# Graph neighbour-mean update with layer norm and slice attention over nodes

A Trainium2 kernel in raw Bass, and a series of changes to it. Each change is traced through the code, then its result is given.

The kernel runs in stages, each with its own buffers and one block for each engine it uses. The first stage loads weights and edges and sorts the edges if they are unsorted. The second gathers node rows for 98 chunks of 128 edges, averages them and scatters products into `nbr`; the third passes 196 pairs of node tiles through two layer norms, a softmax over slices and the slice sums in `bank[6]` and `bank[7]`; later stages compute attention over the slice tokens and the output. The loops over chunks, pairs and groups are software-pipelined by `run_steps`, which unrolls a first turn, runs a hardware loop and then drains. Semaphores that count pairs, chunks or groups order the engines, and small rings of slots are reused once the counts show that their last reader is done.

## The inputs

The reference program's inputs, by name, type and shape:

~~~text
x: float32 [50000, 256]
src: int32 [12500]
dst: int32 [12500]
L0_gnn_W: float32 [512, 256]
L0_gnn_b: float32 [256]
L0_ffn_W_fx: float32 [256, 512]
L0_ffn_b_fx: float32 [512]
L0_ffn_W_x: float32 [256, 512]
L0_ffn_b_x: float32 [512]
L0_ffn_W_slice: float32 [64, 64]
L0_ffn_b_slice: float32 [64]
L0_ffn_W_q: float32 [64, 64]
L0_ffn_W_k: float32 [64, 64]
L0_ffn_W_v: float32 [64, 64]
L0_ffn_W_out: float32 [512, 256]
L0_ffn_b_out: float32 [256]
L0_ffn_temperature: float32 [1, 8, 1, 1]
~~~

## The kernel

This version passes the check below. Parts that the changes do not touch are left out, as marked.

~~~python
from contextlib import ExitStack
import concourse.bass as bass
from concourse import mybir
F32 = mybir.dt.float32
F32R = mybir.dt.float32r
BF16 = mybir.dt.bfloat16
I32 = mybir.dt.int32
ALU = mybir.AluOpType
ACT = mybir.ActivationFunctionType
AX = mybir.AxisListType.X
P = 128
D = 256
NODES = 50000
EDGES = 12500
HEADS, HD, SLICES = 8, 64, 64
HG = HEADS * SLICES
KC = D // P
HC = HG // P
TILES = 4
GROUP = P * TILES
GROUPS = -(-NODES // GROUP)
LAST_ROWS = (NODES - (GROUPS - 1) * GROUP) // TILES
assert (NODES - (GROUPS - 1) * GROUP) % TILES == 0
PAIRS = GROUPS * 2
CHUNKS = -(-EDGES // P)
SLOTS = CHUNKS * P
TAIL_EDGES = EDGES - (CHUNKS - 1) * P
NO_NODE = 1 << 17
SKIP = 1 << 20
LN_EPS = 1e-5
NORM_EPS = 1e-12
SCALE = HD ** -0.5
def at_least(engine, sem, value):
    if not isinstance(value, int) or value > 0:
        engine.wait_ge(sem, value)
def run_steps(engine, items, lag, unroll, peel, step):
    full = items // unroll
    for s in range(peel * unroll):
        step(s // unroll, s % unroll)
    with engine.Fori(peel, full) as turn:
        for j in range(unroll):
            step(turn, j)
    for s in range(full * unroll, items + lag):
        step(s // unroll, s % unroll)
def inside(n, total):
    return not isinstance(n, int) or 0 <= n < total
def row(view, n):
    return view[bass.ds(n, 1)].rearrange("a p d -> (a p) d")
def build(nc, x, src, dst, gW, gb, W_fx, b_fx, W_x, b_x, W_slice, b_slice, W_q, W_k, W_v, W_out, b_out,
          temperature, out):
    with ExitStack() as ctx:
        def sb(name, shape, dt=F32, stack=ctx):
            return stack.enter_context(nc.sbuf_tensor(name, shape, dt))
        def sem(name):
            return ctx.enter_context(nc.semaphore(name))
        gated = {nc.gpsimd: sem("pool_gates"), nc.vector: sem("vector_gates")}
        def gate(engine):
            engine.sem_inc(gated[engine], 1)
        ctx.enter_context(nc.allow_non_contiguous_dma("broadcast rows of the small weights"))
        bank = [ctx.enter_context(nc.psum_tensor(f"bank{i}", [P, 512], F32)) for i in range(8)]
        e_src = nc.dram_tensor("e_src", (SLOTS, 1), I32).ap()
        e_dst = nc.dram_tensor("e_dst", (SLOTS + P, 1), I32).ap()
        nbr = nc.dram_tensor("nbr", (GROUPS * GROUP, D), F32).ap()
        x1_s = nc.dram_tensor("x1_s", (GROUPS * GROUP, D), F32).ap()
        wT_s = nc.dram_tensor("wT_s", (PAIRS, P, 2 * HG), F32).ap()
# ... lines 66 to 77 left out
        CH = sb("CH", [P, KC, HG], F32R)
        CL = sb("CL", [P, KC, HG], F32R)
# ... lines 80 to 93 left out
        with ExitStack() as stage:
            PIECE = SLOTS // 4
# ... lines 96 to 165 left out
            def _(sp):
# ... lines 167 to 180 left out
                by_chunk = e_dst[0:SLOTS].rearrange("(c i) a -> c (i a)", i=P)
                sp.dma_start(by_chunk, dst_r[:, :]).then_inc(kept, 16)
                sp.dma_start(e_src.rearrange("(c i) a -> c (i a)", i=P), src_r[:, :]).then_inc(kept, 16)
                sp.dma_start(e_dst[SLOTS:SLOTS + P - TAIL_EDGES].rearrange("(c i) a -> c (i a)", c=1),
                             dst_r[CHUNKS - 1:CHUNKS, TAIL_EDGES:P]).then_inc(kept, 16)
                sp.wait_ge(order_done, 1)
                sp.wait_ge(raw_ready, 1)
                sp.dma_start(dst_r[:, :], by_chunk).then_inc(again, 16)
                sp.dma_start(nxt_r[:, :], e_dst[1:SLOTS + 1].rearrange("(c i) a -> c (i a)", i=P)).then_inc(again, 16)
                sp.dma_start(src_r[:, :], e_src.rearrange("(c i) a -> c (i a)", i=P)).then_inc(again, 16)
                sp.wait_ge(again, 3 * 16)
            @block.scalar
            def _(act):
                act.dma_start(ws[:, :], W_slice).then_inc(small, 16)
                act.dma_start(bxT[:, :], b_x.rearrange("(h d) -> d h", d=HD)).then_inc(small, 16)
                act.dma_start(bs[:, :], b_slice.partition_broadcast(P)).then_inc(small, 16)
                act.dma_start(tinv[:, :], temperature.rearrange("a h b c -> (a h b c)").partition_broadcast(P)).then_inc(small, 16)
                act.dma_start(bz_f[:, :], gb.partition_broadcast(P)).then_inc(small, 16)
                act.dma_start(bo_f[:, :], b_out.partition_broadcast(P)).then_inc(small, 16)
                act.dma_start(WfxA[:, 0, :], W_fx[0:P]).then_inc(small, 16)
                act.dma_start(WfxA[0:P - 1, 1, :], W_fx[P + 1:D]).then_inc(small, 16)
                act.dma_start(WfxA[P - 1:P, 1, :], b_fx.rearrange("(a n) -> a n", a=1)).then_inc(small, 16)
                act.dma_start(wfx_mid[:, :], W_fx[P:P + 1].rearrange("a n -> (a n)").partition_broadcast(P)).then_inc(small, 16)
                act.dma_start(wq[:, :], W_q).then_inc(small, 16)
                act.dma_start(wk[:, :], W_k).then_inc(small, 16)
                act.dma_start(wv[:, :], W_v).then_inc(small, 16)
                act.dma_start(wo[:, :, :], W_out.rearrange("(h d) n -> d h n", d=HD)).then_inc(small, 16)
                for q in range(4):
                    act.wait_ge(wx_turned, q + 1)
                    act.activation(wxT[:, 2 * q:2 * q + 2, :].rearrange("d h c -> d (h c)"), bank[q][0:HD, :],
                                   ACT.Copy).then_inc(wx_copied, 1)
                act.wait_ge(fx_sub, 2)
                act.dma_start(WfxA[P - 1:P, 1, :], b_fx.rearrange("(a n) -> a n", a=1)).then_inc(bfx_in, 16)
                act.wait_ge(small, 14 * 16)
                act.wait_ge(bfx_in, 16)
            @block.gpsimd
            def _(pool):
                pool.memset(dst_r[:, :], NO_NODE).then_inc(filled, 1)
                pool.memset(nxt_r[:, :], NO_NODE).then_inc(filled, 1)
                pool.memset(src_r[:, :], 0).then_inc(filled, 1)
                pool.memset(ident[:, :], 0.0).then_inc(consts, 1)
                pool.memset(pick_last[:, :], 0.0).then_inc(consts, 1)
                pool.memset(last_row[:, :], 0.0).then_inc(consts, 1)
                pool.memset(ones_bf[:, :], 1.0).then_inc(consts, 1)
                pool.memset(minus_half[:, :], -0.5).then_inc(consts, 1)
                pool.wait_ge(consts, 5)
                pool.affine_select(out=ident[:, :], in_=ident[:, :], compare_op=ALU.not_equal, fill=1.0,
                                   base=0, pattern=[[-1, P]], channel_multiplier=1).then_inc(selected, 1)
# ... lines 229 to 235 left out
                with pool.If(unsorted > 0):
                    pool.iota(before[:, :], [[1, PIECE]], base=0, channel_multiplier=0,
                              allow_small_or_imprecise_dtypes=True).then_inc(fall_iota, 1)
                    for q in range(4):
                        pool.iota(edge_id[:, q, :], [[P, CHUNKS]], base=-q * PIECE, channel_multiplier=1,
                                  allow_small_or_imprecise_dtypes=True).then_inc(fall_iota, 1)
                    for q in range(4):
                        pool.dma_start(all_i[:, :], e_dst[q * PIECE:(q + 1) * PIECE].rearrange("n a -> (n a)").partition_broadcast(P)).then_inc(all_in, 16)
                        pool.wait_ge(ranked, q + 1)
                    pool.memset(spare[:, :], 0.0).then_inc(chunks_scattered, 1)
                    with pool.Fori(0, CHUNKS) as c:
                        pool.wait_ge(ranked, c + 5)
                        gate(pool)
                        pool.indirect_dma_start(e_dst[0:SLOTS, :], bass.IndirectOffsetOnAxis(ap=rank_i[:, 0:1], axis=0),
                                                moved[:, 0:1], None).then_inc(scattered, 16)
                        pool.indirect_dma_start(e_src, bass.IndirectOffsetOnAxis(ap=rank_i[:, 0:1], axis=0),
                                                moved[:, 1:2], None).then_inc(scattered, 16)
                        pool.wait_ge(scattered, c * 32 + 32)
                        gate(pool)
                        pool.memset(spare[:, :], 0.0).then_inc(chunks_scattered, 1)
                pool.memset(spare[:, :], 0.0).then_inc(order_done, 1)
            @block.vector
            def _(v):
                done = [0]
                def then(instruction):
# ... lines 261 to 272 left out
                v.wait_ge(raw_turned, 1)
                v.tensor_copy(raw[:, 0, :], bank[4][:, 0:CHUNKS]).then_inc(raw_ready, 1)
                then(v.tensor_copy(raw[:, 1, :], bank[4][:, P:P + CHUNKS]))
                v.wait_ge(flag_ready, 1)
                unsorted = v.value_load(flag[0:1, 0:1], min_val=0, max_val=1)
                with v.If(unsorted > 0):
                    for q in range(4):
                        v.wait_ge(all_in, 16 * (q + 1))
                        v.tensor_copy(all_f[:, q, :], all_i[:, :]).then_inc(ranked, 1)
                    v.wait_ge(fall_iota, 5)
                    v.wait_ge(ranked, 4)
                    with v.Fori(0, CHUNKS) as c:
                        for q in range(4):
                            v.tensor_scalar(place[:, :], before[:, :], edge_id[:, q, bass.ds(c, 1)], -0.5,
                                            ALU.is_lt, ALU.mult).then_inc(counted, 1)
                            v.wait_ge(counted, c * 13 + 3 * q + 1)
                            v.tensor_tensor(place[:, :], place[:, :], all_f[:, q, :], ALU.add).then_inc(counted, 1)
# ... lines 290 to 330 left out
                for k in range(KC):
                    v.tensor_tensor(WfxA[:, k, :], WfxA[:, k, :], wfx_mid[:, :], ALU.subtract).then_inc(fx_sub, 1)
                v.wait_ge(again, 3 * 16)
                v.tensor_copy(rows_f[:, 0, :], dst_r[:, :])
# ... lines 335 to 372 left out
        with ExitStack() as stage:
# ... lines 374 to 412 left out
            U = 8
            block = stage.enter_context(nc.Block())
            @block.sync
            def _(sp):
                sp.wait_ge(zero_set, 1)
                assert GROUPS % 7 == 0
                for q in range(GROUPS // 7):
                    sp.dma_start(nbr_g[7 * q:7 * q + 7].rearrange("g p d -> p g d"),
                                 zeros[:, :].rearrange("p (g d) -> p g d", g=7)).then_inc(zeroed, 16)
                sp.wait_ge(zeroed, 16 * (GROUPS // 7))
                for i in range(4):
                    sp.wait_ge(scattered_rows[i], 16 * len(range(i, CHUNKS, 4)))
            @block.gpsimd
            def _(pool):
                pool.memset(xe[:, :, D:D + 1], 1.0).then_inc(ones_set, 1)
                pool.memset(xe[:, :, D + 1:D + 2], 0.0).then_inc(ones_set, 1)
                def step(turn, j):
                    n = turn * U + j
                    if inside(n, CHUNKS):
                        at_least(pool, xe_ready, n - 3)
                        pool.wait_ge(indexed, n + 1)
                        gate(pool)
                        pool.indirect_dma_start(xg[:, j % 4, :], None, x,
                                                bass.IndirectOffsetOnAxis(ap=g_idx[:, j % 4:j % 4 + 1], axis=0)
                                                ).then_inc(gathered[j % 4], 16)
                    n = turn * U + j - 2
                    if inside(n, CHUNKS):
                        r = (j - 2) % 4
                        pool.wait_ge(e_eps, n + 1)
                        pool.tensor_tensor(e_rstd[:, r:r + 1], e_var[:, r:r + 1], minus_half[:, 0:1],
                                           ALU.pow).then_inc(e_pow, 1)
                    n = turn * U + j - 8
                    if inside(n, CHUNKS):
                        r = j % 4
                        pool.wait_ge(zeroed, 16 * (GROUPS // 7))
                        pool.wait_ge(targeted, n + 1)
                        pool.wait_ge(product_ready, n + 1)
                        gate(pool)
                        pool.indirect_dma_start(nbr, bass.IndirectOffsetOnAxis(ap=s_idx[:, r:r + 1], axis=0),
                                                product[:, r, :], None, bounds_check=NODES - 1,
                                                oob_is_err=False).then_inc(scattered_rows[r], 16)
                run_steps(pool, CHUNKS, 8, U, 1, step)
            @block.vector
            def _(v):
                v.memset(zeros[:, :], 0.0).then_inc(zero_set, 1)
                def step(turn, j):
                    n = turn * U + j
                    if inside(n, CHUNKS):
                        r = j % 4
                        at_least(v, gathered[r], (turn * 2 + j // 4) * 16)
                        gate(v)
                        v.tensor_copy(key[:, j:j + 1], key_col[:, bass.ds(n, 1)])
                        v.tensor_copy(g_idx[:, r:r + 1], src_i[:, bass.ds(n, 1)]).then_inc(indexed, 1)
                    n = turn * U + j - 2
                    if inside(n, CHUNKS):
                        r = (j - 2) % 4
                        v.wait_ge(gathered[r], (turn * 2 + (j - 2) // 4) * 16 + 16)
                        v.bn_stats(e_bn[:, r, :], xg[:, r, :]).then_inc(e_stats, 1)
                        v.wait_ge(e_stats, n + 1)
                        gate(v)
                        v.bn_aggr(e_mv[:, r, :], e_bn[:, r, :]).then_inc(e_aggr, 1)
                        v.wait_ge(e_aggr, n + 1)
                        v.tensor_scalar(e_var[:, r:r + 1], e_mv[:, r, 1:2], LN_EPS, None, ALU.add).then_inc(e_eps, 1)
                    n = turn * U + j - 3
                    if inside(n, CHUNKS):
                        r, m = (j - 3) % 4, (j - 3) % 2
                        v.wait_ge(spread, n + 1)
                        at_least(v, summed, n - 1)
                        if not (isinstance(n, int) and n == 0):
                            v.tensor_scalar(carried[:, m, :], bank[m][:, 0:P], key[:, (j - 4) % 8:(j - 4) % 8 + 1],
                                            last_row[:, 0:1], ALU.is_equal, ALU.mult)
# ... lines 484 to 486 left out
                        v.tensor_scalar(xe[:, r, 0:D], xg[:, r, :], e_mv[:, r, 0:1], e_rstd[:, r:r + 1],
                                        ALU.subtract, ALU.mult).then_inc(xe_ready, 1)
                    n = turn * U + j - 5
                    if inside(n, CHUNKS):
# ... lines 491 to 495 left out
                        v.tensor_scalar(mean[:, m, :], total[:, r, 0:D], r_count[:, m:m + 1], None,
                                        ALU.mult).then_inc(mean_ready, 1)
                    n = turn * U + j - 7
                    if inside(n, CHUNKS):
# ... lines 500 to 505 left out
            def _(pe):
                pe.wait_ge(ones_set, 2)
                def step(turn, j):
                    n = turn * U + j - 2
                    if inside(n, CHUNKS):
# ... lines 511 to 513 left out
                        pe.matmul(bank[(j - 2) % 2][:, 0:P], key[:, r:r + 1].to_broadcast([P, P]), ident[:, :],
                                  start=True, stop=True).then_inc(spread, 1)
                    n = turn * U + j - 4
                    if inside(n, CHUNKS):
# ... lines 518 to 547 left out
            def _(act):
                def step(turn, j):
                    n = turn * U + j - 4
                    if inside(n, CHUNKS):
                        r, m = (j - 4) % 4, (j - 4) % 2
                        at_least(act, mean_ready, n - 3)
                        act.wait_ge(summed, n + 1)
                        act.activation(total[:, r, :], bank[2 + m][:, 0:D + 2], ACT.Copy).then_inc(total_ready, 1)
                    n = turn * U + j - 6
                    if inside(n, CHUNKS):
                        m = (j - 6) % 2
                        at_least(act, multiplied, n - 1)
                        act.wait_ge(mean_turned, n + 1)
                        act.activation(meanT[:, m, :], bank[4 + m][:, 0:D], ACT.Copy).then_inc(meanT_ready, 1)
                    n = turn * U + j - 7
                    if inside(n, CHUNKS):
                        r, m = (j - 7) % 4, (j - 7) % 2
                        at_least(act, scattered_rows[r], (turn * 2 + (j - 7) // 4) * 16)
                        act.wait_ge(multiplied, n + 1)
                        act.activation(product[:, r, :], bank[6 + m][:, 0:D], ACT.Copy).then_inc(product_ready, 1)
                run_steps(act, CHUNKS, 8, U, 1, step)
        with ExitStack() as stage:
            xs = sb("xs", [P, 4, TILES, D], stack=stage)
            ns = sb("ns", [P, 4, TILES, D], stack=stage)
            bn1 = sb("bn1", [P, 2, 2, 6], stack=stage)
            mv1 = sb("mv1", [P, 2, 2, 2], stack=stage)
            var1 = sb("var1", [P, 2, 2], stack=stage)
            rstd1 = sb("rstd1", [P, 2, 2], stack=stage)
            xn = sb("xn", [P, 2, 2, D], stack=stage)
            xnTH = sb("xnTH", [P, 2, 2 * D], F32R, stack=stage)
            xnTL = sb("xnTL", [P, 2, 2 * D], F32R, stack=stage)
            z = sb("z", [P, 2, 2 * D], stack=stage)
            relu = sb("relu", [P, 2, 2 * D], stack=stage)
            square = sb("square", [P, 2, 2 * D], stack=stage)
            norm2 = sb("norm2", [P, 2, 2], stack=stage)
            norm2c = sb("norm2c", [P, 2, 2], stack=stage)
            inv = sb("inv", [P, 2, 2], stack=stage)
            x1 = sb("x1", [P, 4, TILES, D], stack=stage)
            bn2 = sb("bn2", [P, 2, 2, 6], stack=stage)
            mv2 = sb("mv2", [P, 2, 2, 2], stack=stage)
            var2 = sb("var2", [P, 2, 2], stack=stage)
            rstd2 = sb("rstd2", [P, 2, 2], stack=stage)
            y = sb("y", [P, 8, 2, D + 1], stack=stage)
            yTH = sb("yTH", [P, 2, 2 * D], F32R, stack=stage)
            yTL = sb("yTL", [P, 2, 2 * D], F32R, stack=stage)
            top = sb("top", [P, 2, 2 * HEADS], stack=stage)
            e = sb("e", [P, 2, 2 * HG], stack=stage)
            esum = sb("esum", [P, 2, 2 * HEADS], stack=stage)
            erec = sb("erec", [P, 2, 2 * HEADS], stack=stage)
            w = sb("w", [P, 2, 2 * HG], stack=stage)
            wT = sb("wT", [P, 4, 2 * HG], stack=stage)
            zero_bf = sb("zero_bf", [P, P], BF16, stack=stage)
            x_in = [sem(f"x_in{i}") for i in range(4)]
            x1_out = [sem(f"x1_out{i}") for i in range(4)]
            wT_out = [sem(f"wT_out{i}") for i in range(4)]
            ones_y = sem("y_ones_set")
            stats1 = sem("stats1")
            aggr1 = sem("aggr1")
            var1_ready = sem("var1_ready")
            rstd1_ready = sem("rstd1_ready")
            xn_ready = sem("xn_ready")
            xn_turned = sem("xn_turned")
            xnTH_ready = sem("xnTH_ready")
            xnTL_ready = sem("xnTL_ready")
# ... lines 612 to 636 left out
            BX, BY, BZ, BL, BW, BS = 0, 1, 2, 3, 5, 6
            U = 8
            LAG = 8
            block = stage.enter_context(nc.Block())
            def heads(ap):
                return ap.rearrange("p (h g) -> p h g", g=SLICES)
            @block.sync
            def _(sp):
                def step(turn, j):
                    g = turn * U + j
                    if inside(g, GROUPS):
                        r = j % 4
                        at_least(sp, x1_ready, 2 * g - 6)
                        if isinstance(g, int) and g == GROUPS - 1:
                            sp.dma_start(xs[0:LAST_ROWS, r].rearrange("p j d -> p (j d)"), x_last).then_inc(x_in[r], 16)
                        else:
                            sp.dma_start(xs[:, r].rearrange("p j d -> p (j d)"), row(x_g, g)).then_inc(x_in[r], 16)
                        sp.dma_start(ns[:, r].rearrange("p j d -> p (j d)"), row(nbr_g, g)).then_inc(x_in[r], 16)
                    g = turn * U + j - 3
                    if inside(g, GROUPS):
                        r = (j - 3) % 4
                        sp.wait_ge(x1_ready, 2 * g + 2)
                        sp.dma_start(row(x1_g, g), x1[:, r].rearrange("p j d -> p (j d)")).then_inc(x1_out[r], 16)
                    for t in range(2):
                        n = (turn * U + j - 6) * 2 + t
                        if inside(n, PAIRS):
                            r = ((j - 6) * 2 + t) % 4
                            sp.wait_ge(wT_ready, 2 * n + 2)
                            sp.dma_start(row(wT_s, n), wT[:, r, :]).then_inc(wT_out[r], 16)
                run_steps(sp, GROUPS, 6, U, 1, step)
                for i in range(4):
                    sp.wait_ge(x1_out[i], 16 * len(range(i, GROUPS, 4)))
                    sp.wait_ge(wT_out[i], 16 * len(range(i, PAIRS, 4)))
            @block.gpsimd
            def _(pool):
                pool.memset(y[:, :, :, D:D + 1], 1.0).then_inc(ones_y, 1)
                pool.memset(zero_bf[:, :], 0.0).then_inc(ones_y, 1)
                def step(turn, j):
                    n = turn * U + j
                    if inside(n, PAIRS):
                        r, gslot, t0 = j % 2, (j // 2) % 4, (j % 2) * 2
                        pool.wait_ge(var1_ready, n + 1)
                        pool.tensor_tensor(rstd1[:, r, :], var1[:, r, :], minus_half[:, 0:2],
                                           ALU.pow).then_inc(rstd1_ready, 1)
                        at_least(pool, xn_turned, n - 1)
                        pool.wait_ge(rstd1_ready, n + 1)
                        gate(pool)
                        for t in range(2):
                            last = pool.tensor_scalar(xn[:, r, t, :], xs[:, gslot, t0 + t, :], mv1[:, r, t, 0:1],
                                                      rstd1[:, r, t:t + 1], ALU.subtract, ALU.mult)
                        last.then_inc(xn_ready, 1)
                    n = turn * U + j - 4
                    if inside(n, PAIRS):
                        r, gslot, t0 = j % 2, ((j - 4) // 2) % 4, (j % 2) * 2
                        pool.wait_ge(var2_ready, n + 1)
                        pool.tensor_tensor(rstd2[:, r, :], var2[:, r, :], minus_half[:, 0:2],
                                           ALU.pow).then_inc(rstd2_ready, 1)
                        pool.wait_ge(rstd2_ready, n + 1)
                        gate(pool)
                        for t in range(2):
                            last = pool.tensor_scalar(y[:, (j - 4) % 8, t, 0:D], x1[:, gslot, t0 + t, :],
                                                      mv2[:, r, t, 0:1], rstd2[:, r, t:t + 1],
                                                      ALU.subtract, ALU.mult)
                        last.then_inc(y_ready, 1)
                    n = turn * U + j - 7
                    if inside(n, PAIRS):
                        r = (j - 7) % 2
                        at_least(pool, sums_in, n - 1)
                        pool.wait_ge(erec_ready, n + 1)
                        pool.tensor_tensor(heads(w[:, r, :]), heads(e[:, r, :]),
                                           erec[:, r, :].unsqueeze(2).to_broadcast([P, 2 * HEADS, SLICES]),
                                           ALU.mult).then_inc(w_ready, 1)
                    n = turn * U + j - 2
                    if inside(n, PAIRS):
# ... lines 711 to 716 left out
            def _(v):
                def step(turn, j):
                    n = turn * U + j - 7
                    if inside(n, PAIRS):
                        r = (j - 7) % 2
                        v.wait_ge(exp_ready, n + 1)
                        v.reduce_sum(esum[:, r, :], heads(e[:, r, :]), AX).then_inc(esum_ready, 1)
                        v.wait_ge(esum_ready, n + 1)
                        v.reciprocal(erec[:, r, :], esum[:, r, :]).then_inc(erec_ready, 1)
                    n = turn * U + j - 1
                    if inside(n, PAIRS):
                        r = (j - 1) % 2
                        at_least(v, z_done, n - 1)
                        v.wait_ge(xnTH_ready, n + 1)
                        v.tensor_tensor(xnTL[:, r, :], bank[BX][:, :], xnTH[:, r, :].bitcast(F32),
                                        ALU.subtract).then_inc(xnTL_ready, 1)
                    n = turn * U + j - 5
                    if inside(n, PAIRS):
# ... lines 735 to 737 left out
                        v.tensor_tensor(yTL[:, r, :], bank[BY][:, :], yTH[:, r, :].bitcast(F32),
                                        ALU.subtract).then_inc(yTL_ready, 1)
                    n = turn * U + j - 3
                    if inside(n, PAIRS):
                        r, gslot, t0 = (j - 3) % 2, ((j - 3) // 2) % 4, ((j - 3) % 2) * 2
                        v.wait_ge(inv_ready, n + 1)
                        if (j - 3) % 2 == 0:
                            at_least(v, x1_out[gslot], (turn + (j - 3) // 8) * 16)
                        for t in range(2):
                            last = v.scalar_tensor_tensor(x1[:, gslot, t0 + t, :], relu[:, r, t * D:(t + 1) * D],
                                                          inv[:, r, t:t + 1], xs[:, gslot, t0 + t, :],
                                                          ALU.mult, ALU.add)
                        last.then_inc(x1_ready, 1)
                        v.wait_ge(x1_ready, n + 1)
                        for t in range(2):
                            last = v.bn_stats(bn2[:, r, t, :], x1[:, gslot, t0 + t, :])
                        last.then_inc(stats2, 1)
                        at_least(v, y_ready, n - 1)
                        v.wait_ge(stats2, n + 1)
                        gate(v)
                        for t in range(2):
                            last = v.bn_aggr(mv2[:, r, t, :], bn2[:, r, t, :])
                        last.then_inc(aggr2, 1)
                        v.wait_ge(aggr2, n + 1)
                        v.tensor_scalar(var2[:, r, :], mv2[:, r, :, 1], LN_EPS, None, ALU.add).then_inc(var2_ready, 1)
                    n = turn * U + j
                    if inside(n, PAIRS):
                        r, gslot, t0 = j % 2, (j // 2) % 4, (j % 2) * 2
                        v.wait_ge(x_in[gslot], turn * 32 + 32)
                        for t in range(2):
                            last = v.bn_stats(bn1[:, r, t, :], xs[:, gslot, t0 + t, :])
                        last.then_inc(stats1, 1)
                        at_least(v, xn_ready, n - 1)
                        v.wait_ge(stats1, n + 1)
                        gate(v)
                        for t in range(2):
                            last = v.bn_aggr(mv1[:, r, t, :], bn1[:, r, t, :])
                        last.then_inc(aggr1, 1)
                        v.wait_ge(aggr1, n + 1)
                        v.tensor_scalar(var1[:, r, :], mv1[:, r, :, 1], LN_EPS, None, ALU.add).then_inc(var1_ready, 1)
                    n = turn * U + j - 2
                    if inside(n, PAIRS):
                        r, gslot, t0 = j % 2, ((j - 2) // 2) % 4, (j % 2) * 2
                        at_least(v, relu_ready, n - 1)
                        v.wait_ge(z_done, n + 1)
                        v.tensor_tensor(z[:, r, :], bank[BZ][:, :],
                                        ns[:, gslot, t0:t0 + 2, :].rearrange("p t d -> p (t d)"),
                                        ALU.add).then_inc(z_ready, 1)
                    n = turn * U + j - 6
                    if inside(n, PAIRS):
                        r = (j - 6) % 2
                        at_least(v, w_ready, n - 1)
                        for t in range(2):
                            v.wait_ge(logits_done, 2 * n + t + 1)
                            v.reduce_max(top[:, r, t * HEADS:(t + 1) * HEADS], heads(bank[BL + t][:, :]),
                                         AX).then_inc(top_ready, 1)
                            v.wait_ge(top_ready, 2 * n + t + 1)
                            v.tensor_tensor(heads(e[:, r, t * HG:(t + 1) * HG]), heads(bank[BL + t][:, :]),
                                            top[:, r, t * HEADS:(t + 1) * HEADS].unsqueeze(2).to_broadcast([P, HEADS, SLICES]),
                                            ALU.subtract).then_inc(shifted, 1)
                    n = turn * U + j - 2
                    if inside(n, PAIRS):
                        r = j % 2
                        v.wait_ge(norm2_ready, n + 1)
                        v.tensor_scalar(norm2c[:, r, :], norm2[:, r, :], NORM_EPS * NORM_EPS, None,
                                        ALU.max).then_inc(norm2c_ready, 1)
                run_steps(v, PAIRS, LAG, U, 1, step)
            @block.scalar
            def _(act):
                def step(turn, j):
                    n = turn * U + j - 1
                    if inside(n, PAIRS):
                        r = (j - 1) % 2
                        at_least(act, z_done, n - 1)
                        act.wait_ge(xn_turned, n + 1)
                        act.activation(xnTH[:, r, :], bank[BX][:, :], ACT.Copy).then_inc(xnTH_ready, 1)
                    n = turn * U + j - 5
# ... lines 815 to 820 left out
                    if inside(n, PAIRS):
                        r = j % 2
                        at_least(act, x1_ready, n - 1)
                        act.wait_ge(z_ready, n + 1)
                        act.activation(relu[:, r, :], z[:, r, :], ACT.Relu).then_inc(relu_ready, 1)
                        act.wait_ge(relu_ready, n + 1)
                        for t in range(2):
                            last = act.activation(square[:, r, t * D:(t + 1) * D], relu[:, r, t * D:(t + 1) * D], ACT.Square,
                                                  accum_out=norm2[:, r, t:t + 1])
                        last.then_inc(norm2_ready, 1)
                    n = turn * U + j - 6
                    if inside(n, PAIRS):
                        r = (j - 6) % 2
                        act.wait_ge(shifted, 2 * n + 2)
# ... lines 835 to 839 left out
                        for t in range(2):
                            act.wait_ge(w_turned, 2 * n + t + 1)
                            act.activation(wT[:, r, t * HG:(t + 1) * HG], bank[BW][:, :], ACT.Copy).then_inc(wT_ready, 1)
                run_steps(act, PAIRS, LAG, U, 1, step)
            @block.tensor
            def _(pe):
                pe.wait_ge(ones_y, 2)
                for k in range(KC):
                    pe.matmul(bank[BS + k][:, :], zero_bf[:, :], bias_l[:, :], start=True, stop=False)
                def step(turn, j):
                    n = turn * U + j - 1
                    if inside(n, PAIRS):
                        r = (j - 1) % 2
                        pe.wait_ge(xn_ready, n + 1)
                        at_least(pe, xnTL_ready, n)
                        for t in range(2):
                            for k in range(KC):
                                last = pe.transpose(bank[BX][:, t * D + k * P:t * D + (k + 1) * P],
                                                    xn[:, r, t, k * P:(k + 1) * P], ident[:, :])
                        last.then_inc(xn_turned, 1)
                    n = turn * U + j - 5
                    if inside(n, PAIRS):
                        r = (j - 5) % 8
                        pe.wait_ge(y_ready, n + 1)
                        at_least(pe, yTL_ready, n)
                        for t in range(2):
                            for k in range(KC):
                                last = pe.transpose(bank[BY][:, t * D + k * P:t * D + (k + 1) * P],
                                                    y[:, r, t, k * P:(k + 1) * P], ident[:, :])
# ... lines 869 to 884 left out
                    if inside(n, PAIRS):
                        r = (j - 6) % 2
                        pe.wait_ge(yTL_ready, n + 1)
                        for t in range(2):
                            at_least(pe, shifted, 2 * n + t - 1)
                            pe.matmul(bank[BL + t][:, :], ones_bf[:, :], bias_l[:, :], start=True, stop=False)
                            for k in range(KC):
                                at = slice(t * D + k * P, t * D + (k + 1) * P)
                                pe.matmul(bank[BL + t][:, :], yTH[:, r, at], CL[:, k, :], start=False, stop=False)
                                pe.matmul(bank[BL + t][:, :], yTL[:, r, at], CH[:, k, :], start=False, stop=False)
                                last = pe.matmul(bank[BL + t][:, :], yTH[:, r, at], CH[:, k, :], start=False,
                                                 stop=(k == KC - 1))
                            last.then_inc(logits_done, 1)
                    n = turn * U + j - 8
                    if inside(n, PAIRS):
                        r, ry = j % 2, j % 8
                        rows = LAST_ROWS if isinstance(n, int) and n >= PAIRS - 2 else P
                        pe.wait_ge(w_ready, n + 1)
                        for t in range(2):
                            at_least(pe, wT_ready, 2 * n + t)
                            for k in range(HC):
                                last = pe.transpose(bank[BW][:, k * P:(k + 1) * P],
                                                    w[:, r, t * HG + k * P:t * HG + (k + 1) * P], ident[:, :])
                            last.then_inc(w_turned, 1)
                            for k in range(KC):
                                last = pe.matmul(bank[BS + k][:, :], y[0:rows, ry, t, k * (P + 1):k * (P + 1) + P],
                                                 w[0:rows, r, t * HG:(t + 1) * HG],
                                                 start=False,
                                                 stop=(isinstance(n, int) and n == PAIRS - 1 and t == 1))
                        last.then_inc(sums_in, 1)
                run_steps(pe, PAIRS, LAG, U, 1, step)
        MH = sb("MH", [P, HC, D], F32R)
        ML = sb("ML", [P, HC, D], F32R)
        with ExitStack() as stage:
            zt = sb("zt", [P, KC, HG], stack=stage)
            norm_b = sb("norm_b", [P, HG], stack=stage)
            norm_r = sb("norm_r", [P, HG], stack=stage)
            ztn = sb("ztn", [P, KC, HG], stack=stage)
            tokT = sb("tokT", [HD, HG], stack=stage)
            qT = sb("qT", [HD, HG], stack=stage)
# ... lines 925 to 934 left out
            M = sb("M", [P, HC, D], stack=stage)
# ... lines 936 to 945 left out
            def _(pe):
                pe.wait_ge(tv, 1)
                pe.matmul(bank[0][:, :], pick_last[:, :], zt[:, 1, :], start=True, stop=True).then_inc(tp, 1)
                pe.wait_ge(tv, 5)
                for h in range(HEADS):
# ... lines 951 to 1018 left out
            def _(act):
                act.wait_ge(tv, 11)
                act.activation(att[:, :], att[:, :], ACT.Exp, scale=SCALE).then_inc(ta, 1)
            @block.sync
            def _(sp):
                sp.wait_ge(tv, 20)
                by_half = m_head[:, :, :].rearrange("p (c a) n -> p c a n", a=2)
                sp.dma_start(M[0:SLICES, :, :], by_half[:, :, 0, :]).then_inc(m_in, 16)
                sp.dma_start(M[SLICES:P, :, :], by_half[:, :, 1, :]).then_inc(m_in, 16)
        with ExitStack() as stage:
# ... lines 1029 to 1040 left out
            U = 4
            block = stage.enter_context(nc.Block())
            @block.sync
            def _(sp):
                def step(turn, j):
                    g = turn * U + j
                    if inside(g, GROUPS):
                        at_least(sp, added, 2 * g - 6)
                        sp.dma_start(wTg[:, j, :].rearrange("p (a n) -> p a n", a=2),
                                     wT_g[bass.ds(g, 1)].rearrange("g p a n -> (g p) a n")).then_inc(w_in[j], 16)
                        sp.dma_start(x1g[:, j, :], row(x1_g, g)).then_inc(w_in[j], 16)
                    g = turn * U + j - 2
                    if inside(g, GROUPS):
                        r = j % 2
                        sp.wait_ge(added, 2 * g + 2)
                        if isinstance(g, int) and g == GROUPS - 1:
                            sp.dma_start(out_last, res[0:LAST_ROWS, r, :]).then_inc(out_sent[r], 16)
                        else:
                            sp.dma_start(row(out_g, g), res[:, r, :]).then_inc(out_sent[r], 16)
                run_steps(sp, GROUPS, 2, U, 1, step)
                for i in range(2):
                    sp.wait_ge(out_sent[i], 16 * (GROUPS // 2))
            @block.scalar
            def _(act):
                def step(turn, j):
                    g = turn * U + j
                    if inside(g, GROUPS):
                        act.wait_ge(w_in[j], turn * 32 + 32)
                        at_least(act, mixed, 2 * g - 2)
                        act.activation(wTH[:, j % 2, :], wTg[:, j, :], ACT.Copy).then_inc(high, 1)
                run_steps(act, GROUPS, 0, U, 1, step)
            @block.vector
            def _(v):
                def step(turn, j):
                    g = turn * U + j
                    if inside(g, GROUPS):
                        at_least(v, mixed, 2 * g - 2)
                        v.wait_ge(high, g + 1)
                        v.tensor_tensor(wTL[:, j % 2, :], wTg[:, j, :], wTH[:, j % 2, :].bitcast(F32),
                                        ALU.subtract).then_inc(low, 1)
                    g = turn * U + j - 1
                    if inside(g, GROUPS):
                        r, x_slot = (j - 1) % 2, (j - 1) % 4
                        at_least(v, out_sent[r], (turn * 2 + (j - 1) // 2) * 16)
                        for q in range(2):
                            v.wait_ge(mixed, 2 * g + q + 1)
                            v.tensor_tensor(res[:, r, q * 2 * D:(q + 1) * 2 * D], bank[2 * r + q][:, :],
                                            x1g[:, x_slot, q * 2 * D:(q + 1) * 2 * D], ALU.add).then_inc(added, 1)
                run_steps(v, GROUPS, 1, U, 1, step)
            @block.tensor
            def _(pe):
                def step(turn, j):
                    g = turn * U + j
                    if inside(g, GROUPS):
                        r = j % 2
                        pe.wait_ge(low, g + 1)
                        for q in range(2):
                            at_least(pe, added, 2 * g + q - 3)
                            for t in range(2):
                                to = bank[2 * r + q][:, t * D:(t + 1) * D]
                                pe.matmul(to, ones_bf[:, :], bias_o[:, :], start=True, stop=False)
                                for k in range(HC):
                                    at = slice(((q * 2 + t) * HC + k) * P, ((q * 2 + t) * HC + k + 1) * P)
                                    pe.matmul(to, wTH[:, r, at], ML[:, k, :], start=False, stop=False)
                                    pe.matmul(to, wTL[:, r, at], MH[:, k, :], start=False, stop=False)
                                    last = pe.matmul(to, wTH[:, r, at], MH[:, k, :], start=False,
                                                     stop=(k == HC - 1))
                            last.then_inc(mixed, 1)
                run_steps(pe, GROUPS, 0, U, 1, step)
_INS = ["x", "src", "dst", "L0_gnn_W", "L0_gnn_b", "L0_ffn_W_fx", "L0_ffn_b_fx", "L0_ffn_W_x", "L0_ffn_b_x",
        "L0_ffn_W_slice", "L0_ffn_b_slice", "L0_ffn_W_q", "L0_ffn_W_k", "L0_ffn_W_v", "L0_ffn_W_out",
        "L0_ffn_b_out", "L0_ffn_temperature"]
def kernel(**inputs):
# ... lines 1114 to 1119 left out
    for name in _INS:
        a = _np.ascontiguousarray(inputs[name])
        arrays[f"in_{name}"] = a
        args.append(nc.dram_tensor(f"in_{name}", a.shape, _mybir.dt.from_np(a.dtype), kind="ExternalInput").ap())
    result = nc.dram_tensor("out_x", (NODES, D), F32, kind="ExternalOutput").ap()
# ... lines 1125 to 1128 left out
~~~

## The check

Each version is built for the chip and then run in the instruction-level simulator with its race detector on. The run must end, and the outputs must be finite and agree with the reference within bounds. A version can fail by a data race (a PSUM bank conflict among them), a semaphore race, a deadlock, NaN or inf, wrong values, a read of memory that it has not written, or a refusal by the build. The simulator fills memory that was never written with NaN and refuses most reads of bytes that still belong to an earlier tile.

## Change 1, to the kernel above

~~~diff
--- before.py
+++ after.py
@@ -795,6 +795,16 @@
                             v.tensor_tensor(heads(e[:, r, t * HG:(t + 1) * HG]), heads(bank[BL + t][:, :]),
                                             top[:, r, t * HEADS:(t + 1) * HEADS].unsqueeze(2).to_broadcast([P, HEADS, SLICES]),
                                             ALU.subtract).then_inc(shifted, 1)
+                    n = turn * U + j
+                    if inside(n, PAIRS):
+                        r, gslot, t0 = j % 2, (j // 2) % 4, (j % 2) * 2
+                        at_least(v, xn_turned, n - 1)
+                        v.wait_ge(rstd1_ready, n + 1)
+                        gate(v)
+                        for t in range(2):
+                            last = v.tensor_scalar(xn[:, r, t, :], xs[:, gslot, t0 + t, :], mv1[:, r, t, 0:1],
+                                                   rstd1[:, r, t:t + 1], ALU.subtract, ALU.mult)
+                        last.then_inc(xn_ready, 1)
                     n = turn * U + j - 2
                     if inside(n, PAIRS):
                         r = j % 2
~~~

The change adds to the vector engine's `step` a block that computes `xn` and increments `xn_ready`, while the gpsimd block that does the same stays. Two things are to be checked: whether the writes of `xn` by the two engines are ordered against each other and the transposes, and whether each count of `xn_ready` still stands for the pair that its waiters assume.

For pair 0, gpsimd computes `rstd1[:, 0, :]` and raises `rstd1_ready` to 1. Its next waits are `at_least(pool, xn_turned, n - 1)`, which is no wait at -1, and `pool.wait_ge(rstd1_ready, n + 1)`; then it writes `xn[:, 0, 0, :]`. The vector engine's new block has the same conditions: no wait on `xn_turned`, `v.wait_ge(rstd1_ready, n + 1)`, a gate, a write of `xn[:, 0, 0, :]`. One count of 1 releases both engines. The vector write is ordered behind gpsimd's `ALU.pow` but not behind the gpsimd write that follows it, so both write the same 256 columns unordered: a data race on `xn`.

`xn_ready` is a second fault. Each engine raises it once per pair, so pair 0 alone brings it to 2. The transposes of pair 1 wait for `n + 1`, which is 2, and can read `xn[:, 1]` before it is written; on a chip that gives wrong values. The double write is met first, since it happens in pair 0, while the early count first releases a reader of unwritten data at pair 1.

Verdict: it fails with a data race.

Result: the version failed with a data race.

~~~text
RaceCondition: Single-core race (core 0)
WRITE(xn) without proper synchronization with prior op WRITE(xn) which is Pool instruction #318, but this WRITE is only synchronized with Pool instructions through #317.
Prior Instruction I-2376 :  PL TensorScalarPtr out=[dt.float32@xn_set:[[1024, 128], [1, 256]]] in=[dt.float32@xs_set:[[4096, 128], [1, 256]], dt.float32@mv1_set:[[8, 128], [1, 1]], dt.float32@rstd1_set:[[4, 128], [1, 1]]] op0=AluOpType.subtract reverse0=False op1=AluOpType.mult reverse1=False apply_transpose=False is_tensor_scalar_addr=False is_scalar_tensor_tensor=False is_tensor_tensor_scan=False negate_second_output=False 
[cut]
~~~

## Change 2, to the kernel above

~~~diff
--- before.py
+++ after.py
@@ -578,7 +578,7 @@
             xnTL = sb("xnTL", [P, 2, 2 * D], F32R, stack=stage)
             z = sb("z", [P, 2, 2 * D], stack=stage)
             relu = sb("relu", [P, 2, 2 * D], stack=stage)
-            square = sb("square", [P, 2, 2 * D], stack=stage)
+            square = sb("square", [P, D], stack=stage)
             norm2 = sb("norm2", [P, 2, 2], stack=stage)
             norm2c = sb("norm2c", [P, 2, 2], stack=stage)
             inv = sb("inv", [P, 2, 2], stack=stage)
@@ -596,7 +596,6 @@
             erec = sb("erec", [P, 2, 2 * HEADS], stack=stage)
             w = sb("w", [P, 2, 2 * HG], stack=stage)
             wT = sb("wT", [P, 4, 2 * HG], stack=stage)
-            zero_bf = sb("zero_bf", [P, P], BF16, stack=stage)
             x_in = [sem(f"x_in{i}") for i in range(4)]
             x1_out = [sem(f"x1_out{i}") for i in range(4)]
             wT_out = [sem(f"wT_out{i}") for i in range(4)]
@@ -670,7 +669,6 @@
             @block.gpsimd
             def _(pool):
                 pool.memset(y[:, :, :, D:D + 1], 1.0).then_inc(ones_y, 1)
-                pool.memset(zero_bf[:, :], 0.0).then_inc(ones_y, 1)
                 def step(turn, j):
                     n = turn * U + j
                     if inside(n, PAIRS):
@@ -825,7 +823,7 @@
                         act.activation(relu[:, r, :], z[:, r, :], ACT.Relu).then_inc(relu_ready, 1)
                         act.wait_ge(relu_ready, n + 1)
                         for t in range(2):
-                            last = act.activation(square[:, r, t * D:(t + 1) * D], relu[:, r, t * D:(t + 1) * D], ACT.Square,
+                            last = act.activation(square[:, :], relu[:, r, t * D:(t + 1) * D], ACT.Square,
                                                   accum_out=norm2[:, r, t:t + 1])
                         last.then_inc(norm2_ready, 1)
                     n = turn * U + j - 6
@@ -843,9 +841,7 @@
                 run_steps(act, PAIRS, LAG, U, 1, step)
             @block.tensor
             def _(pe):
-                pe.wait_ge(ones_y, 2)
-                for k in range(KC):
-                    pe.matmul(bank[BS + k][:, :], zero_bf[:, :], bias_l[:, :], start=True, stop=False)
+                pe.wait_ge(ones_y, 1)
                 def step(turn, j):
                     n = turn * U + j - 1
                     if inside(n, PAIRS):
~~~

The change removes `zero_bf` and the matmuls that seed `bank[BS + k]` with it, lowers the `ones_y` wait to 1, and shrinks `square` to one `[P, D]` buffer. Two things are to be checked: whether the sums in `bank[BS + k]` begin free of earlier contents with `start=False` throughout, and whether successive activations may write the same `square` without a wait between them.

`KC` is 256 / 128 = 2 and `BS` is 6, so the sums use `bank[6]` and `bank[7]`. The diff removes the two `start=True` matmuls into them, and the sums matmul has the constant `start=False`. The edge stage used these banks too: its activation reads `bank[6 + m][:, 0:D]`. The Trainium skill, "PSUM — Partial Sum Buffer", states that a group whose first matmul lacks `first_mm` adds onto stale data where the written-bit is set. That is one fault.

`square` now has 256 columns in all, and both turns of `for t in range(2)` write `square[:, :]`. The `relu_ready` wait stands before the loop, and the activation of t = 0 carries no increment: `last.then_inc(norm2_ready, 1)` marks the second alone. Nothing orders the two writes, a data race on `square`. The value passed on is `norm2`, in separate columns, and no printed line reads `square`, so this overlap breaks the detector's rule without changing a value that is used.

It is met first: the sums wait for `w_ready`, `w` waits for `erec_ready`, and the vector engine raises that in step 7, after waiting in step 2 for `norm2_ready`.

Verdict: it fails with a data race.

Result: the version failed with a data race.

~~~text
RaceCondition: Single-core race (core 0)
WRITE(square) without proper synchronization with prior op WRITE(square) which is Activation instruction #317, but this WRITE is only synchronized with Activation instructions through #316.
Prior Instruction I-3830 : ACT Activation wait:S[relu_ready]>=1 out=[dt.float32@square_set:[[256, 128], [1, 256]], dt.float32@norm2_set:[[4, 128], [1, 1]]] in=[dt.float32@relu_set:[[1024, 128], [1, 256]], 0, 1, 0] func=ActivationFunctionType.Square 
Current Instruction I-3831 : ACT Activation out=[dt.float32@square_set:[[256, 128], [1, 256]], dt.float32@norm2_set+1:[[4, 128], [1, 1]]] in=[dt.float32@relu_set+256:[[1024, 128], [1, 256]], 0, 1, 0] func=ActivationFunctionType.Square  update:S[norm2_ready]++1
~~~

## Change 3, to the kernel above

~~~diff
--- before.py
+++ after.py
@@ -674,30 +674,18 @@
                 def step(turn, j):
                     n = turn * U + j
                     if inside(n, PAIRS):
-                        r, gslot, t0 = j % 2, (j // 2) % 4, (j % 2) * 2
+                        r = j % 2
+                        at_least(pool, xn_ready, n - 1)
                         pool.wait_ge(var1_ready, n + 1)
                         pool.tensor_tensor(rstd1[:, r, :], var1[:, r, :], minus_half[:, 0:2],
                                            ALU.pow).then_inc(rstd1_ready, 1)
-                        at_least(pool, xn_turned, n - 1)
-                        pool.wait_ge(rstd1_ready, n + 1)
-                        gate(pool)
-                        for t in range(2):
-                            last = pool.tensor_scalar(xn[:, r, t, :], xs[:, gslot, t0 + t, :], mv1[:, r, t, 0:1],
-                                                      rstd1[:, r, t:t + 1], ALU.subtract, ALU.mult)
-                        last.then_inc(xn_ready, 1)
-                    n = turn * U + j - 4
-                    if inside(n, PAIRS):
-                        r, gslot, t0 = j % 2, ((j - 4) // 2) % 4, (j % 2) * 2
+                    n = turn * U + j - 3
+                    if inside(n, PAIRS):
+                        r = (j - 3) % 2
+                        at_least(pool, y_ready, n - 1)
                         pool.wait_ge(var2_ready, n + 1)
                         pool.tensor_tensor(rstd2[:, r, :], var2[:, r, :], minus_half[:, 0:2],
                                            ALU.pow).then_inc(rstd2_ready, 1)
-                        pool.wait_ge(rstd2_ready, n + 1)
-                        gate(pool)
-                        for t in range(2):
-                            last = pool.tensor_scalar(y[:, (j - 4) % 8, t, 0:D], x1[:, gslot, t0 + t, :],
-                                                      mv2[:, r, t, 0:1], rstd2[:, r, t:t + 1],
-                                                      ALU.subtract, ALU.mult)
-                        last.then_inc(y_ready, 1)
                     n = turn * U + j - 7
                     if inside(n, PAIRS):
                         r = (j - 7) % 2
@@ -723,6 +711,16 @@
                         v.reduce_sum(esum[:, r, :], heads(e[:, r, :]), AX).then_inc(esum_ready, 1)
                         v.wait_ge(esum_ready, n + 1)
                         v.reciprocal(erec[:, r, :], esum[:, r, :]).then_inc(erec_ready, 1)
+                    n = turn * U + j - 4
+                    if inside(n, PAIRS):
+                        r, gslot, t0 = j % 2, ((j - 4) // 2) % 4, (j % 2) * 2
+                        v.wait_ge(rstd2_ready, n + 1)
+                        gate(v)
+                        for t in range(2):
+                            last = v.tensor_scalar(y[:, (j - 4) % 8, t, 0:D], x1[:, gslot, t0 + t, :],
+                                                   mv2[:, r, t, 0:1], rstd2[:, r, t:t + 1],
+                                                   ALU.subtract, ALU.mult)
+                        last.then_inc(y_ready, 1)
                     n = turn * U + j - 1
                     if inside(n, PAIRS):
                         r = (j - 1) % 2
@@ -752,7 +750,6 @@
                         for t in range(2):
                             last = v.bn_stats(bn2[:, r, t, :], x1[:, gslot, t0 + t, :])
                         last.then_inc(stats2, 1)
-                        at_least(v, y_ready, n - 1)
                         v.wait_ge(stats2, n + 1)
                         gate(v)
                         for t in range(2):
@@ -795,6 +792,16 @@
                             v.tensor_tensor(heads(e[:, r, t * HG:(t + 1) * HG]), heads(bank[BL + t][:, :]),
                                             top[:, r, t * HEADS:(t + 1) * HEADS].unsqueeze(2).to_broadcast([P, HEADS, SLICES]),
                                             ALU.subtract).then_inc(shifted, 1)
+                    n = turn * U + j
+                    if inside(n, PAIRS):
+                        r, gslot, t0 = j % 2, (j // 2) % 4, (j % 2) * 2
+                        at_least(v, xn_turned, n - 1)
+                        v.wait_ge(rstd1_ready, n + 1)
+                        gate(v)
+                        for t in range(2):
+                            last = v.tensor_scalar(xn[:, r, t, :], xs[:, gslot, t0 + t, :], mv1[:, r, t, 0:1],
+                                                   rstd1[:, r, t:t + 1], ALU.subtract, ALU.mult)
+                        last.then_inc(xn_ready, 1)
                     n = turn * U + j - 2
                     if inside(n, PAIRS):
                         r = j % 2
~~~

The change moves the computation of `xn` and `y` from gpsimd to the vector engine, and gpsimd computes `rstd2` one step earlier under new `xn_ready` and `y_ready` waits. Two things are to be checked: whether the vector and gpsimd waits within a step form no cycle, and whether every reuse of `y`, `mv2` and `rstd2` slots stays ordered after the last reader.

In step s, gpsimd waits for `var1_ready` of pair s and `var2_ready` of pair s - 3, both raised in vector step s. The vector engine waits for `rstd2_ready` of pair s - 4, from gpsimd step s - 1, and `rstd1_ready` of pair s, from gpsimd's first block, whose `var1_ready` the vector engine raises ahead of its `xn` block. Behind the `rstd2` block gpsimd holds work for pairs s - 7 and s - 2, none for s - 3. The new `xn_ready` and `y_ready` waits point to vector steps s - 2 and s - 1. No circle closes.

`rstd2` of pair n waits for `y_ready` n - 1, the `y` write of pair n - 2, its slot's last reader. `mv2` of pair n is written in vector step n + 3; that same reader ran in step n + 2 of one strict FIFO queue, and `v.wait_ge(stats2, n + 1)` awaits a later instruction there. `y` has eight slots: pair n needs gpsimd step n + 3, and gpsimd's `w` block in step n + 1 already waited for `sums_in` n - 7, the last read of pair n - 8.

Verdict: it passes the check.

Result: the version passed the check.
